# Adaptive-layer-norm causal attention block followed by a top-8 mixture of experts

A Trainium2 kernel in raw Bass, and a series of changes to it. Each change is traced through the code, then its result is given.

The kernel gives each engine its own instruction stream and orders the streams with counting semaphores. For each batch the tensor engine transposes the normalised input, projects q, k and v, and computes causal scores in chunks that rotate through PSUM banks 4 to 6, while the vector engine reduces the row maxima and the scalar engine computes the exponentials. Rounds are pipelined: the round of batch `it` also finishes attention, output projection, residual, router and slot assignment for batch `it - 1`. After the rounds, the vector engine steps through the experts from inputs loaded by the sync engine. Most experts' outputs are accumulated into DRAM sums by indirect DMAs from GpSimd, and the `OWN` experts' outputs are split into a high and a low part on chip together with a token-match matrix.

## The inputs

The reference program's inputs, by name, type and shape:

~~~text
L0_attn_x: float32 [4, 256, 256]
L0_attn_Wq: float32 [256, 256]
L0_attn_bq: float32 [256]
L0_attn_Wk: float32 [256, 256]
L0_attn_bk: float32 [256]
L0_attn_Wv: float32 [256, 256]
L0_attn_bv: float32 [256]
L0_attn_Wo: float32 [256, 256]
L0_attn_bo: float32 [256]
L0_ffn_router_weight: float32 [64, 256]
L0_ffn_gate_up_proj: float32 [64, 256, 192]
L0_ffn_down_proj: float32 [64, 96, 256]
L0_c: float32 [4, 256]
L0_wmod: float32 [256, 1536]
~~~

## The kernel

This version passes the check below. Parts that the changes do not touch are left out, as marked.

~~~python
import concourse.bass as bass
from concourse import mybir
from contextlib import ExitStack
def adaln_moe_program(nc, x, wqkvT, bias, woT, routerT, gate_up, down, cond, wmod,
                      rope, consts, token_ids, token_row, out):
    FP32, BF16, FP16 = mybir.dt.float32, mybir.dt.bfloat16, mybir.dt.float16
    I32, U32, FP32R = mybir.dt.int32, mybir.dt.uint32, mybir.dt.float32r
    ACT, ALU, AX = mybir.ActivationFunctionType, mybir.AluOpType, mybir.AxisListType
    B, S, H = x.shape
    P = 128
    TPB = S // P
    HC = H // P
    NH = 16
    D = H // NH
    E, _, GU = gate_up.shape
    I = GU // 2
    K = 8
    CAP = 128
    TOK = B * S
    SLOTS = E * CAP
    ROW = H + 4
    NACC = 3
    RING = 16
    SPREAD = tuple(range(8, 58, 7))
    OWN = SPREAD + tuple(range(E - 4, E))
    ADDED = tuple(e for e in range(E) if e not in OWN)
    NADD = len(ADDED)
    NPICK = len(OWN)
    NSPREAD = len(SPREAD)
    QUARTER = TOK // 4
    LOW_BITS = 12
    CUTS = 4
    ACCROWS = TOK + CAP
    EW = HC * (GU + 1) + H
    EARLY = 32
    GRP = 8
    SCALE = 1.0 / float(D) ** 0.5
    EPS = 1e-5
    FAR = -3.0e38
    BIGSLOT = 2 * SLOTS
    BEHIND = (6, 7)
    SCATTERED = K * (B * TPB - 1) - len(BEHIND)
    slot_rows = nc.dram_tensor("slot_rows", [SLOTS, ROW], FP32, kind="Internal").ap()
    sums = [nc.dram_tensor(f"sum{a}", [ACCROWS, H], FP32, kind="Internal").ap() for a in range(NACC)]
    mod_dram = nc.dram_tensor("mod_rows", [B, 2 * H], FP32, kind="Internal").ap()
    ctx = ExitStack()
    with ctx:
        def sb(name, shape, dt=FP32):
            return ctx.enter_context(nc.sbuf_tensor(name, shape, dt))
        def sem(name):
            return ctx.enter_context(nc.semaphore(name))
# ... lines 52 to 62 left out
        NXE = 8
# ... lines 64 to 90 left out
        SC = TPB * S - P
# ... lines 92 to 111 left out
        q_split = scratch([TPB, NH, 4, D], FP16)
        k_split = scratch([TPB, NH, 4, D], FP16)
        wqkv_sb = scratch([HC, 3 * H])
        AFTER_PV = 5
        AFTER_O = 8
        AFTER_RESIDUAL = 11
        AFTER_QK = 19
        ANYTIME = 28
        at = EARLY * EW + 3 * 512 + TPB * NH * 32
        before = region(arena, at, at + NH * S // 4)
        bias_p = before([3, P], BF16, parts=4 * H // P)
        at += NH * S // 4 + 512
        before = region(arena, at, at + TPB * H)
        bias_f = before([2, P], parts=4 * H // P)
        at += TPB * H + 2 * HC * S + HC * H + 3 * H
        before = region(arena, at, at + 2 * 4 * SC)
        wmod_sb = before([HC, 6 * H])
        early = region(stage, 0, stage.shape[1])
        rope_sb = sb("rope_sb", [P, TPB, 2, D])
        kz = sb("kz", [P, NH, S], FP16)
        kz_part = [kz[:, 2 * n:2 * n + 2, :].bitcast(FP32).rearrange("p a d -> p (a d)") for n in range(8)]
        ye_ring = [ye_more[:, n, :] for n in range(5)] + kz_part[4:8] + kz_part[0:4]
        ye_ring += [rows[:, t, 0:H] for t in range(TPB)] + [zero_row[:, 0:H]]
        sent = early([2, TPB, ROW])
        sent_idx = early([2, TPB, K], U32)
        rows2 = early([TPB, ROW])
        slot_idx2 = early([TPB, K], U32)
        ident16 = early([P], FP16)
        identb = early([P], BF16)
        maskb = early([P], BF16)
        maskTb = early([P], BF16)
        prefixb = early([P], BF16)
        onesb = sb("onesb", [P, P], BF16)[:, :]
        pickb = early([NH, P], BF16)
        ones3 = early([P], BF16, parts=3)
        bias3 = early([4 * H], BF16, parts=3)
        condT = sb("condT", [P, 4, HC, B])
        modT = sb("modT", [P, 4, B])
        modT2 = sb("modT2", [P, 4, B])
        stats = sb("stats", [P, B * TPB, 6])
        mv1 = sb("mv1", [P, B * TPB, 2])
        neg_mean = sb("neg_mean", [P, B * TPB])
        dump = h2T
        rs1 = sb("rs1", [P, 4, B * TPB])
        mv2 = sb("mv2", [P, TPB, 2])
        rs2 = sb("rs2", [P, 4, TPB])
        rmax = sb("rmax", [P, TPB, NH])
        negr = early([TPB, NH])
        neg2 = early([TPB, P // NH, NH], BF16)
        negT = early([S], BF16)
        rden = sb("rden", [P, TPB, NH])
        logit = early([TPB, E])
        logit_rep = early([TPB, E])
        top8 = sb("top8", [P, TPB, K])
        exp8 = sb("exp8", [P, TPB, K])
        sum8 = sb("sum8", [P, TPB])
        sel = early([TPB, E], BF16)
        seen = early([TPB + 1, E], BF16)
        code = early([2, TPB, E])
        code8 = sb("code8", [P, TPB, K])
        slot_idx = sb("slot_idx", [P, TPB, K], U32)
        bank = [ctx.enter_context(nc.psum_tensor(f"bank{i}", [P, 512], FP32)) for i in range(8)]
        bank16 = [b[:, :].bitcast(FP16) for b in bank]
# ... lines 175 to 294 left out
        def picked(n, c0, c1):
            return own[n][:, c0:c1]
        def own_high(n):
            return own[n][:, TOK:TOK + H]
        def own_low(n):
            return own[n][:, TOK + H:TOK + 2 * H]
        def sum_of(i):
            return i % NACC
        def adds_before(i, a):
            return sum(1 for n in range(i) if sum_of(n) == a)
        fold_order = sorted(range(NACC), key=lambda a: max(i for i in range(NADD) if sum_of(i) == a))
        whole = fold_order[0]
        def late_bank(b, t):
            return bank[b + t][:, 0:H] if b == B - 1 else bank[b][:, t * H:(t + 1) * H]
        ALL = range(TPB)
        chunks = [(g, 0, 4, 0) for g in range(4)] + [(g, i0, 2, 1) for g in range(4) for i0 in (0, 2)]
        def back_bank(what, alt):
            return bank[{"attT": (6, 3), "o": (7, 1, 0), "h2T": (0, 2), "router": (7, 1)}[what][alt]]
        def probs_last(n):
            return last_probs[:, n % 3, :]
        def tiles(ts):
            return slice(ts[0], ts[-1] + 1)
        def own_rows(b):
            return isinstance(b, int) and b == B - 2
        def rows_of(b):
            return rows2 if own_rows(b) else rows
        def slots_of(b):
            return slot_idx2 if own_rows(b) else slot_idx
        def wait_rows_free(eng, b):
            eng.wait_ge(g_free, (1, 2, 1, 3)[b] if isinstance(b, int) else b + 1)
        def router_column(k, e0, e1):
            c = k * (GU + 1) + GU
            return expert_w[:, e0:e1, c:c + 1]
        def router_entries(k, e0, e1):
            return router_sb[:, k, e0:e1].rearrange("p (e o) -> p e o", o=1)
        r2 = rope2.rearrange("p (t h) -> p t h", t=TPB)
        def rope_part(t, n):
            return (rope1[:, t, n * H:(n + 1) * H].rearrange("p (h o d) -> p h o d", h=NH, o=1)
                    .broadcast_to([P, NH, 2, D]))
# ... lines 334 to 336 left out
            def link(ins):
                n[0] += 1
                ins.then_inc(chain, 1)
                eng.wait_ge(chain, n[0])
            def clear():
                eng.sem_clear(chain)
                n[0] = 0
            return link, clear
        @block.sync
        def _(sp):
# ... lines 347 to 372 left out
            def fill_slots(n):
                sp.dma_start(slot_rows[n * 1024:(n + 1) * 1024, :].rearrange("(e c) r -> c e r", c=CAP),
                             zero_row[:, None, :].broadcast_to([P, 8, ROW])).then_inc(s_fill, 16)
# ... lines 376 to 413 left out
            def load_eight(i):
                for j in range(GRP):
                    load_slots(i, j, False)
            for e in range(GRP, 6 * GRP):
# ... lines 418 to 420 left out
                if e in token_behind:
                    c = token_behind[e]
                    sp.dma_start(token_sb[:, c:c + QUARTER],
                                 token_row[:, c:c + QUARTER].broadcast_to([P, QUARTER])).then_inc(s_tr, 16)
            with sp.Fori(6, E // GRP) as i:
                load_eight(i)
# ... lines 427 to 437 left out
        def _(pool):
# ... lines 439 to 467 left out
            nc.gpsimd.tensor_copy(prefixb, cst[:, 3 * P:4 * P])
            nc.gpsimd.tensor_copy(pickb[:, :, :], cst[:, 4 * P:4 * P + NH, None].broadcast_to([P, NH, P])).then_inc(g_csts, 1)
            pool.wait_ge(s_w2, 32)
            for k in range(HC):
# ... lines 472 to 553 left out
            def add_expert(i, e):
# ... lines 555 to 557 left out
                if adds_before(i, a):
                    pool.wait_ge(added[a], 16 * adds_before(i, a))
                    pool.indirect_dma_start(sums[a], where, ye_ring[i % RING], None,
                                            compute_op=ALU.add).then_inc(added[a], 16)
                else:
                    pool.indirect_dma_start(sums[a], where, ye_ring[i % RING], None).then_inc(added[a], 16)
            for i, e in enumerate(ADDED):
                add_expert(i, e)
        @block.scalar
        def _(act):
# ... lines 568 to 571 left out
            def rstd_guess(rs):
                link(nc.scalar.activation(rs[:, 1, :], rs[:, 0, :], ACT.Ln))
                return nc.scalar.activation(rs[:, 2, :], rs[:, 1, :], ACT.Exp, scale=-0.5)
# ... lines 575 to 577 left out
            def front(it):
                act.wait_ge(p_xnT, it + 1)
                for k in range(HC):
                    nc.scalar.activation(h1T[:, k, :], bank[3][:, k * S:(k + 1) * S], ACT.Identity,
                                         bias=modT[:, k, bass.ts(it, 1)], scale=modT[:, 2 + k, bass.ts(it, 1)]).then_inc(a_h1T, 1)
            def high(it, t):
                act.wait_ge(v_rope, TPB * it + t + 1)
                nc.scalar.activation(q_split[:, t, :, 0:2, :], rope_part(t, 0), ACT.Copy).then_inc(a_hi, 1)
                nc.scalar.activation(k_split[:, t, :, 0::2, :], rope_part(t, 1), ACT.Copy).then_inc(a_hi, 1)
            def softmax(b, it):
                n = 0
                for g in range(4):
                    if g >= 2:
                        act.wait_ge(p_pv, 4 * b + g - 1)
                    for part in range(3):
                        act.wait_ge(p_s2, 12 * b + n + 1)
                        dst = probT[:, g % 2, part * 512:(part + 1) * 512]
                        nc.scalar.activation(dst, bank[4 + n % 3][:, :], ACT.Exp, scale=SCALE).then_inc(a_exp, 1)
                        n += 1
                    if it is not None and g in (1, 2):
                        high(it, g - 1)
                    if g >= 2:
                        half = g - 2
                        act.wait_ge(p_pv, 4 * b + 2 * half + 2)
                        nc.scalar.activation(att_sb[:, half, :], bank[7][:, :], ACT.Copy).then_inc(a_att, 1)
            def v_copy(it):
                act.wait_ge(p_v, TPB * (it + 1))
                nc.scalar.activation(v_aug[:, :, :, 0:D], bank[3][:, :].rearrange("p (t h d) -> p t h d", t=TPB, h=NH),
                                     ACT.Copy).then_inc(a_vaug, 1)
            def k_copy(it, t):
                act.wait_ge(p_qkT, 4 * it + 2 * t + 2)
                src = bank16[(0, 3)[t]].rearrange("p (g q) -> p g q", q=P)
                for half in range(2):
                    r = slice(64 * half, 64 * half + 64)
                    nc.scalar.activation(kz[r, half::2, t * P:(t + 1) * P], src[r, :, :], ACT.Copy).then_inc(a_kT, 1)
            def att_copy(ts, n, alt):
# ... lines 614 to 617 left out
            def rstd(ts, n):
                act.wait_ge(v_x2, n)
                rstd_guess(rs2[:, :, tiles(ts)]).then_inc(a_rs2, 1)
# ... lines 621 to 642 left out
            def negs(it):
                act.wait_ge(p_negT, it + 1)
                nc.scalar.activation(negT, bankb[0][:, 0:S], ACT.Copy).then_inc(a_negT, 1)
# ... lines 646 to 674 left out
            def last_exp(n):
                if n >= 3:
                    act.wait_ge(p_pv, 4 * (B - 1) + (n - 2 if n < 8 else 5 + (n - 7) // 2))
                act.wait_ge(p_s2, 12 * (B - 1) + n + 1)
                nc.scalar.activation(probs_last(n), bank[1 + n % 2 if n < 4 else 4 + n % 3][:, :], ACT.Exp,
                                     scale=SCALE).then_inc(a_exp, 1)
# ... lines 681 to 762 left out
            def high_of_own(n):
                act.wait_ge(v_cut, n + 1)
                nc.scalar.activation(own_high(n), own_cut[:, n % CUTS, :], ACT.Copy).then_inc(a_high, 1)
            for s in range(E + 3):
                expert_steps(s // GRP, s % GRP, s < GRP, s >= E)
# ... lines 768 to 772 left out
        def _(pe):
            mm = nc.tensor.matmul
            def keep_warm(n, idle=bank[0]):
                for _ in range(n):
                    mm(idle[:, :], onesb, onesb[:, None, :].broadcast_to([P, 4, P]), start=True, stop=True)
# ... lines 778 to 799 left out
            def front(it):
                if not isinstance(it, int) or it > 0:
                    pe.wait_ge(a_kT, 2 * TPB * it)
                pe.wait_ge(v_xn, it + 1)
                for t in range(TPB):
                    for k in range(HC):
                        last = nc.tensor.transpose(bank[3][:, k * S + t * P:k * S + (t + 1) * P],
                                                   xn[:, t, k * P:(k + 1) * P], ident)
                last.then_inc(p_xnT, 1)
            def qkv(it, t, what=(0, 1)):
                pe.wait_ge(a_h1T, HC * (it + 1))
                for n in what:
                    dst, c0, c1 = ((bank[1 + t][:, :], 0, 2 * H), (bank[3][:, t * H:(t + 1) * H], 2 * H, 3 * H))[n]
                    for k in range(HC):
                        mm(dst, h1T[:, k, t * P:(t + 1) * P], wqkv_sb[:, k, c0:c1], start=k == 0, stop=False)
                    if isinstance(it, int) and it == 0 and t == 0:
                        pe.wait_ge(s_b3, 48)
                    mm(dst, ones3, bias3[:, c0:c1], start=False, stop=True).then_inc((p_qkv, p_v)[n], 1)
            def split_transposes(it, t):
                pe.wait_ge(v_split, TPB * it + t + 1)
                if t == 1:
                    pe.wait_ge(a_vaug, it + 1)
                for src, bk in ((q_split, (1, 2)[t]), (k_split, (0, 3)[t])):
                    flat = src[:, t, :, :, :].rearrange("p h a c -> p (h a c)")
                    for g in range(NH // 2):
                        last = nc.tensor.transpose(bank16[bk][:, g * P:(g + 1) * P], flat[:, g * P:(g + 1) * P], ident16)
                    last.then_inc(p_qkT, 1)
            def scores_for_max(it, n0, n1, b):
                for n in range(n0, n1):
                    g, i0, nh, qt = chunks[n]
                    if n in (0, 4):
                        pe.wait_ge(v_qT, TPB * it + qt + 1)
                        pe.wait_ge(a_kT, 2 * (TPB * it + qt + 1))
                    heads = groups[g][i0:i0 + nh]
                    bk = bank[4 + n % 3]
                    if n >= 3:
                        pe.wait_ge(v_max, 12 * it + n - 2)
                    w = (qt + 1) * P
                    view = bk[:, 0:len(heads) * w].rearrange("p (h k) -> p h k", k=w)
                    mm(view[:, :, w - P:w], identb, maskb[:, None, :].broadcast_to([P, len(heads), P]),
                       start=True, stop=False, skip_group_check=True)
                    for i, h in enumerate(heads):
                        last = mm(view[:, i, :], qT[:, h // 2, qt * P:(qt + 1) * P], kz[:, h, 0:w],
                                  start=False, stop=i == len(heads) - 1, skip_group_check=True)
                    last.then_inc(p_s1, 1)
            def neg_transposes(it):
                pe.wait_ge(v_neg, it + 1)
                if not isinstance(it, int) or it > 0:
                    pe.wait_ge(a_rows, it)
# ... lines 849 to 888 left out
            def att_transposes(b):
                pe.wait_ge(a_att, 2 * b + 2)
                for t in range(TPB):
                    for g in range(4):
                        last = nc.tensor.transpose(bank[4 + t][:, g * P:(g + 1) * P],
                                                   att_sb[:, g // 2, (g % 2) * S + t * P:(g % 2) * S + (t + 1) * P], ident)
                    last.then_inc(p_attq, 1)
            def out_transposes(b, ts, alt):
                for t in ts:
                    pe.wait_ge(v_att, TPB * b + t + 1)
                    for k in range(HC):
                        last = nc.tensor.transpose(back_bank("attT", alt)[:, k * S + t * P:k * S + (t + 1) * P],
                                                   att_tok[:, t, k * P:(k + 1) * P], ident)
                last.then_inc(p_attT, 1)
            def o_proj(ts, n, alt, signal=p_o):
                pe.wait_ge(a_attT, n)
                for t in ts:
                    dst = back_bank("o", alt)[:, t * H:(t + 1) * H]
                    for k in range(HC):
                        mm(dst, attT[:, k, t * P:(t + 1) * P], wo_sb[:, k, :], start=k == 0, stop=False)
                    last = mm(dst, ones3, bias3[:, 3 * H:4 * H], start=False, stop=True)
                last.then_inc(signal, 1)
            def h2_transposes(b, ts, n, alt):
                for t in ts:
                    pe.wait_ge(a_xn2, TPB * b + t + 1)
                    for k in range(HC):
                        last = nc.tensor.transpose(back_bank("h2T", alt)[:, k * S + t * P:k * S + (t + 1) * P],
                                                   r2[:, t, k * P:(k + 1) * P], ident)
                last.then_inc(p_h2T, 1)
            def rows_transposes(ts, alt):
                for t in ts:
                    for k in range(HC):
                        last = nc.tensor.transpose(back_bank("h2T", alt)[:, t * H + k * P:t * H + (k + 1) * P],
                                                   h2T[:, k, t * P:(t + 1) * P], ident)
                last.then_inc(p_rows, 1)
            def router(ts, n, alt):
                pe.wait_ge(a_h2T, HC * n)
                for t in ts:
                    for k in range(HC):
                        last = mm(back_bank("router", alt)[:, t * E:(t + 1) * E], h2T[:, k, t * P:(t + 1) * P],
                                  router_sb[:, k, :], start=k == 0, stop=k == HC - 1)
                last.then_inc(p_log, 1)
            def ranks(ts, n, alt):
                pe.wait_ge(v_sel, n)
                for t in ts:
                    dst = back_bank("router", alt)[:, 256 + t * E:256 + (t + 1) * E]
                    mm(dst, prefixb, sel[:, t, :], start=True, stop=False)
                    last = mm(dst, onesb, seen[:, t, :], start=False, stop=True)
                last.then_inc(p_cum, 1)
            def one_round(it):
                b = it - 1
                attend(b)
                split_transposes(it, 0)
                att_transposes(b)
                split_transposes(it, 1)
                out_transposes(b, ALL, 0)
                scores_for_max(it, 0, 2, b)
                o_proj((0,), it, 2, p_o_front)
                o_proj((1,), it, 0)
                front(it + 1)
                scores_for_max(it, 2, 5, b)
                qkv(it + 1, 0, (0,))
                scores_for_max(it, 5, 6, b)
                qkv(it + 1, 0, (1,))
                scores_for_max(it, 6, 7, b)
                h2_transposes(b, ALL, it, 0)
                scores_for_max(it, 7, 9, b)
                router(ALL, it, 0)
                rows_transposes(ALL, 0)
                scores_for_max(it, 9, 11, b)
                qkv(it + 1, 1, (0,))
                ranks(ALL, it, 0)
                scores_for_max(it, 11, 12, b)
                qkv(it + 1, 1, (1,))
                neg_transposes(it)
            def last_scores(n):
                g, t, kt = (n, 0, 0) if n < 4 else ((n - 4) // 2, 1, n % 2)
                if 2 <= n < 4:
                    pe.wait_ge(a_exp, 12 * (B - 1) + n - 1)
                elif n >= 7:
                    pe.wait_ge(a_exp, 12 * (B - 1) + n - 2)
                view = bank[1 + n % 2 if n < 4 else 4 + n % 3][:, :].rearrange("p (h q) -> p h q", q=P)
                if t == kt:
                    mm(view, identb, maskTb[:, None, :].broadcast_to([P, 4, P]),
                       start=True, stop=False, skip_group_check=True)
                for i, h in enumerate(groups[g]):
                    mm(view[:, i, :], kz[:, h, kt * P:(kt + 1) * P], qT[:, h // 2, t * P:(t + 1) * P],
                       start=t != kt and i == 0, stop=False, skip_group_check=True)
                    last = mm(view[:, i, :], pickb[:, h, :], negT[:, t * P:(t + 1) * P],
                              start=False, stop=i == 3, skip_group_check=True)
                last.then_inc(p_s2, 1)
            def last_values(t, g):
                pe.wait_ge(a_exp, 12 * (B - 1) + (g + 1 if t == 0 else 2 * g + 6))
                for kt in range(t + 1):
                    slot = probs_last(g if t == 0 else 4 + 2 * g + kt)
                    for i, h in enumerate(groups[g]):
                        last = mm(bank[(3, 2)[t]][32 * i:32 * i + 32, g * P:(g + 1) * P], v_aug[:, kt, h, :],
                                  slot[:, i * P:(i + 1) * P], start=kt == 0, stop=kt == t, skip_group_check=True)
# ... lines 987 to 993 left out
            def last_neg_transposes(t):
                pe.wait_ge(v_neg, B + t)
                if t == 1:
                    pe.wait_ge(a_rows, B - 1)
                nc.tensor.transpose(bankb[(3, 0)[t]][:, t * P:(t + 1) * P],
                                    neg2[:, t, :, :].rearrange("p c h -> p (c h)"), identb).then_inc(p_negT, 1)
            def last_round():
                it, b = B - 1, B - 2
# ... lines 1002 to 1177 left out
        def _(dve):
            link, clear = linker(dve, vch)
            V = nc.vector
            V.memset(onesb, 1.0).then_inc(v_ones, 1)
            dve.wait_ge(a_tanh, 1)
            link(V.scalar_tensor_tensor(condT[:, 2, :, :], condT[:, 1, :, :], 1.0, condT[:, 0, :, :], ALU.add, ALU.mult))
            V.tensor_scalar(condT[:, 3, :, :], condT[:, 2, :, :], 0.5, None, ALU.mult).then_inc(v_silu, 1)
            def statistics(n0, n1):
                for n in range(n0, n1):
# ... lines 1187 to 1203 left out
            def modulation_columns():
# ... lines 1205 to 1213 left out
                V.scalar_tensor_tensor(g, mod_t[:, 1, :, :], 0.25, mod_t[:, 0, :, :], ALU.max,
                                       ALU.mult).then_inc(v_mod, 1)
            def normalise(it):
                for t in range(TPB):
                    n = TPB * it + t
                    ins = V.tensor_scalar(xn[:, t, :], x_sb[:, n, :], mv1[:, n, 0:1], rs1[:, 3, bass.ts(n, 1)],
                                          ALU.subtract, ALU.mult)
                    if t == TPB - 1:
                        ins.then_inc(v_xn, 1)
                    else:
                        link(ins)
            def rope_tile(it, t):
                dve.wait_ge(p_qkv, TPB * it + t + 1)
                qk = bank[1 + t][:, :]
                pairs = qk.rearrange("p (m i two) -> p m i two", i=D // 2, two=2)
                r2 = rope2.rearrange("p (m i two) -> p m i two", i=D // 2, two=2)
                heads = 2 * NH
                cos = rope_sb[:, t, 0, None, :].broadcast_to([P, heads, D])
                sin = rope_sb[:, t, 1, :].rearrange("p (i two) -> p i two", two=2)
                link(V.tensor_tensor(rope1[:, t, :].rearrange("p (m d) -> p m d", d=D),
                                     qk.rearrange("p (m d) -> p m d", d=D), cos, ALU.mult))
                for o in range(2):
                    link(V.tensor_tensor(r2[:, :, :, o], pairs[:, :, :, 1 - o],
                                         sin[:, None, :, o].broadcast_to([P, heads, D // 2]), ALU.mult))
                V.tensor_tensor(rope1[:, t, :], rope1[:, t, :], rope2, ALU.add).then_inc(v_rope, 1)
                dve.wait_ge(v_rope, TPB * it + t + 1)
            def low(it, t):
                dve.wait_ge(a_hi, 2 * (TPB * it + t + 1))
                link(V.tensor_tensor(q_split[:, t, :, 2:4, :], rope_part(t, 0), q_split[:, t, :, 0:2, :], ALU.subtract))
                V.tensor_tensor(k_split[:, t, :, 1::2, :], rope_part(t, 1), k_split[:, t, :, 0::2, :],
                                ALU.subtract).then_inc(v_split, 1)
            def q_copy(it, t):
                dve.wait_ge(p_qkT, 4 * it + 2 * t + 1)
                src = bank16[(1, 2)[t]].rearrange("p (g q) -> p g q", q=P)
                V.tensor_copy(qT[:, :, t * P:(t + 1) * P], src).then_inc(v_qT, 1)
            def maxima(it, n0, n1):
                for n in range(n0, n1):
                    g, i0, nh, qt = chunks[n]
                    par, half = g // 2, g % 2
                    dve.wait_ge(p_s1, 12 * it + n + 1)
                    w = (qt + 1) * P
                    src = bank[4 + n % 3][:, 0:nh * w].rearrange("p (h k) -> p h k", k=w)
                    h0 = par + 8 * half + 2 * i0
                    V.tensor_reduce(rmax[:, qt, h0:h0 + 2 * nh - 1:2], src, AX.X, ALU.max).then_inc(v_max, 1)
            def split_maxima(it, ts=range(TPB)):
                dve.wait_ge(v_max, 12 * it + (12 if ts[-1] else 4))
                a = slice(ts[0], ts[-1] + 1)
                link(V.tensor_scalar(negr[:, a, :], rmax[:, a, :], -1.0, None, ALU.mult))
                link(V.tensor_copy(neg2[:, a, 0, :], negr[:, a, :]))
                V.tensor_tensor(neg2[:, a, 1, :], negr[:, a, :], neg2[:, a, 0, :], ALU.subtract).then_inc(v_neg, 1)
            def attention_out(b, ts, banks):
                for t in ts:
                    dve.wait_ge(p_attq, TPB * b + t + 1)
                    src = bank[banks[t]][:, :].rearrange("p (m c) -> p m c", c=32)
                    link(V.reciprocal(rden[:, t, :], src[:, :, D]))
                    dst = att_tok[:, t, :].rearrange("p (m par d) -> p par m d", par=2, d=D)
                    V.tensor_tensor(dst, src[:, :, 0:D].rearrange("p (par m) d -> p par m d", par=2),
                                    rden[:, t, :].rearrange("p (par m o) -> p par m o", par=2, o=1).broadcast_to([P, 2, NH // 2, D]),
                                    ALU.mult).then_inc(v_att, 1)
            def residual(b, ts, n, alt):
                dve.wait_ge(p_o, n)
                dve.wait_ge(s_mb, 48)
                for_all = tiles(ts)
                xb = x_sb[:, bass.ds(TPB * b + ts[0], len(ts)), :]
                link(V.tensor_tensor(r2[:, for_all, :], back_bank("o", alt)[:, :].rearrange("p (t h) -> p t h", t=TPB)[:, for_all, :],
                                     mrow(b, ts), ALU.mult))
                link(V.tensor_tensor(xb, xb, r2[:, for_all, :], ALU.add))
                for t in ts:
# ... lines 1282 to 1285 left out
            def residual_by_tile(b, n, banks):
                dve.wait_ge(s_mb, 48)
                for t, done in ((0, p_o_front), (1, p_o)):
                    dve.wait_ge(done, n)
                    xt = x_sb[:, bass.ds(TPB * b + t, 1), :]
                    rt = r2[:, t:t + 1, :]
                    ot = back_bank("o", banks[t])[:, t * H:(t + 1) * H].rearrange("p (t h) -> p t h", t=1)
                    link(V.tensor_tensor(rt, ot, gaB[:, bass.ds(b, 1), :], ALU.mult))
                    link(V.tensor_tensor(xt, xt, rt, ALU.add))
                    link(V.bn_stats(stats[:, t, :], x_sb[:, TPB * b + t, :]))
                for t in ALL:
                    link(V.bn_aggr(mv2[:, t, :], stats[:, t, :]))
                V.tensor_scalar(rs2[:, 0, :], mv2[:, :, 1], EPS, None, ALU.add).then_inc(v_x2, 1)
            def finish_rstd(ts, n):
                a = tiles(ts)
                dve.wait_ge(a_rs2, n)
                refine(rs2[:, :, a])
                V.scalar_tensor_tensor(rs2[:, 1, a], mv2[:, a, 0], -1.0, rs2[:, 3, a], ALU.mult, ALU.mult).then_inc(v_nm, 1)
            def picks(b, ts, n, alt):
                a = tiles(ts)
                wait_rows_free(dve, b)
                dve.wait_ge(p_log, n)
                lg = back_bank("router", alt)[:, 0:TPB * E].rearrange("p (t e) -> p t e", t=TPB)
                if not isinstance(n, int):
                    link(V.tensor_copy(logit[:, a, :], lg[:, a, :]))
                    lg = logit
                for t in ts:
                    link(V.max(top8[:, t, :], lg[:, t, :]))
                for t in ts:
                    link(V.match_replace(logit_rep[:, t, :], top8[:, t, :], lg[:, t, :], FAR))
                last = V.tensor_tensor(sel[:, a, :], lg[:, a, :], logit_rep[:, a, :], ALU.not_equal)
                if len(ts) == TPB:
                    link(last)
                    last = V.tensor_tensor(seen[:, 1, :], seen[:, 0, :], sel[:, 0, :], ALU.add)
                last.then_inc(v_sel, 1)
                V.tensor_scalar(rows_of(b)[:, a, H:H + 1], top8[:, a, 0:1], -1.0, None, ALU.mult).then_inc(v_top, 1)
                dve.wait_ge(v_sel, n)
                if ts == (0,):
                    link(V.tensor_tensor(seen[:, 1, :], seen[:, 0, :], sel[:, 0, :], ALU.add))
                base = cst[:, None, 4 * P + NH:4 * P + NH + E].broadcast_to([P, len(ts), E])
                link(V.tensor_tensor(code[:, 1, a, :], sel[:, a, :], base, ALU.mult))
            def slots(b, ts, n, alt):
                a = tiles(ts)
                dve.wait_ge(p_cum, n)
                rank = back_bank("router", alt)[:, 256:256 + TPB * E].rearrange("p (t e) -> p t e", t=TPB)[:, a, :]
                link(V.scalar_tensor_tensor(code[:, 0, a, :], rank, -1.0, code[:, 1, a, :], ALU.mult, ALU.add))
                V.scalar_tensor_tensor(code[:, 0, a, :], rank, float(CAP), code[:, 0, a, :], ALU.is_le, ALU.mult).then_inc(v_rank, 1)
                dve.wait_ge(v_rank, n + 1)
                if len(ts) == TPB:
                    link(V.tensor_tensor(seen[:, 0, :], seen[:, TPB - 1, :], sel[:, TPB - 1, :], ALU.add))
                for t in ts:
                    link(V.max(code8[:, t, :], code[:, 0, t, :]))
                dve.wait_ge(a_sum, TPB * b + ts[-1] + 1)
                link(V.reciprocal(rows_of(b)[:, a, H + 1], sum8[:, a]))
                for t in ts:
                    V.tensor_scalar(slots_of(b)[:, t, :], code8[:, t, :], -1.0, float(BIGSLOT), ALU.mult, ALU.add).then_inc(v_slot, 1)
            def n_chain():
                return chain_count[0]
            chain_count = [0]
            plain_link, plain_clear = link, clear
            def link(ins):
                chain_count[0] += 1
                plain_link(ins)
            def clear():
                chain_count[0] = 0
                plain_clear()
            def mrow(b, ts):
                ga = last_ga if isinstance(b, int) and b == B - 1 else gaB[:, bass.ts(b, 1), :]
                return ga.broadcast_to([P, len(ts), H])
            normalise(0)
            modulation_front()
            V.memset(seen[:, :, :], 0.0).then_inc(v_rank, 1)
            dve.wait_ge(v_rank, 1)
            link(V.memset(neg2[:, :, :, :], 0.0))
            dve.wait_ge(s_x, 16)
            statistics(TPB, 2 * TPB)
# ... lines 1362 to 1369 left out
            refine(rs1[:, :, TPB:2 * TPB])
            normalise(1)
            q_copy(0, 1)
            maxima(0, 0, 4)
            modulation_columns()
            dve.wait_ge(a_stat, 2)
            V.tensor_scalar(rs1[:, 0, 2 * TPB:], mv1[:, 2 * TPB:, 1], EPS, None, ALU.add).then_inc(v_var1, 1)
            maxima(0, 4, 12)
            split_maxima(0)
            dve.wait_ge(a_rs1, 3)
            refine(rs1[:, :, 2 * TPB:])
            def one_round(it):
                b = it - 1
                rope_tile(it, 0)
                rope_tile(it, 1)
                low(it, 0)
                low(it, 1)
                normalise(it + 1)
                q_copy(it, 0)
                attention_out(b, ALL, (4, 5))
                q_copy(it, 1)
                maxima(it, 0, 2)
                residual_by_tile(b, it, (2, 0))
                maxima(it, 2, 3)
                finish_rstd(ALL, it)
                maxima(it, 3, 9)
                picks(b, ALL, it, 0)
                maxima(it, 9, 12)
                split_maxima(it)
                slots(b, ALL, it, 0)
            def last_joined_round():
                it, b = B - 1, B - 2
                rope_tile(it, 0)
                rope_tile(it, 1)
                low(it, 0)
                low(it, 1)
                q_copy(it, 0)
                attention_out(b, ALL, (4, 5))
                q_copy(it, 1)
                maxima(it, 0, 2)
                residual_by_tile(b, it, (0, 1))
                maxima(it, 2, 3)
                finish_rstd(ALL, it)
                maxima(it, 3, 4)
                split_maxima(it, (0,))
                maxima(it, 4, 7)
                picks(b, ALL, it, 0)
                slots(b, ALL, it, 0)
                maxima(it, 7, 12)
                split_maxima(it, (1,))
            with dve.Fori(1, B - 1) as it:
# ... lines 1421 to 1437 left out
            def expert_steps(s):
                j, first, last_ = s % GRP, s < GRP, s >= E
                if not last_:
                    dve.wait_ge(xe_ld[j], 16 * (s // GRP) + 16)
                    V.tensor_copy(meta[:, 0:3, s:s + 1],
                                  xe[:, j, H:H + 3].rearrange("p (c o) -> p c o", o=1)).then_inc(v_meta, 1)
                if not (first and j < 1) and not (last_ and j > 0):
                    q = (j - 1) % GRP
                    gu = bank[2 + q % 2]
                    dve.wait_ge(a_w, s)
                    if not (first and j < 3):
                        dve.wait_ge(p_hidT, s - 2)
                    link(V.scalar_tensor_tensor(hid0[:, q % 2, :], tanhg[:, q % 2, :], 1.0, gu[:, 0:I], ALU.add, ALU.mult))
                    V.scalar_tensor_tensor(hid[:, q % 2, :], hid0[:, q % 2, :], 0.5, gu[:, I:GU],
                                           ALU.mult, ALU.mult).then_inc(v_hid, 1)
                if not (first and j < 3):
                    e, q = s - 3, (j - 3) % GRP
                    dve.wait_ge(p_ye, e + 1)
                    dve.wait_ge(a_w, e + 1)
                    if e in OWN:
                        dst = own_ye[:, OWN.index(e) % CUTS, :]
                    else:
                        i = ADDED.index(e)
                        dst = ye_ring[i % RING]
                        if i >= RING:
                            a = sum_of(i - RING)
                            dve.wait_ge(added[a], 16 * adds_before(i - RING + 1, a))
                    V.tensor_scalar(dst, bank[6 + q % 2][:, 0:H], gatew[:, q:q + 1], meta[:, 1, e:e + 1],
                                    ALU.mult, ALU.mult).then_inc(v_ye, 1)
            def token_of_slot(n):
                e = OWN[n]
                dve.wait_ge(v_meta, e + 1)
                link(V.tensor_copy(token_f[:, n:n + 1], meta[:, 2, e:e + 1].bitcast(I32)))
            def pick_tokens(n, c0, c1):
                if n == 0:
                    dve.wait_ge(s_tr, 64)
                V.tensor_scalar(picked(n, c0, c1), token_sb[:, c0:c1], token_f[:, n:n + 1], None,
                                ALU.is_equal).then_inc(v_pick, (c1 - c0) // QUARTER)
            def cut_of_own(n):
                dve.wait_ge(v_ye, OWN[n] + 1)
                if n >= CUTS:
                    dve.wait_ge(a_high, n - CUTS + 1)
                V.tensor_tensor(own_cut[:, n % CUTS, :].bitcast(I32), own_ye[:, n % CUTS, :].bitcast(I32),
                                mask.broadcast_to([P, H]), ALU.bitwise_and).then_inc(v_cut, 1)
            def low_of_own(n):
                dve.wait_ge(v_cut, n + 1)
                V.tensor_tensor(own_low(n), own_ye[:, n % CUTS, :], own_cut[:, n % CUTS, :],
                                ALU.subtract).then_inc(v_low, 1)
            link(V.memset(mask, -(1 << LOW_BITS)))
            for s in range(E + 3):
                if s < E and s % RING == 0:
                    clear()
                expert_steps(s)
                for n, e in enumerate(SPREAD):
                    if s == e + 1:
                        token_of_slot(n)
                    elif s == e + 4:
                        cut_of_own(n)
                    elif s == e + 5:
                        low_of_own(n)
                    for c, later in enumerate((2, 6, 7, 8) if n < NSPREAD - 1 else (2, 3, 6, 7)):
                        if s == e + later + (4 if n == 0 else 0):
                            pick_tokens(n, c * QUARTER, (c + 1) * QUARTER)
            for n in range(NSPREAD, NPICK):
                cut_of_own(n)
                token_of_slot(n)
                low_of_own(n)
                pick_tokens(n, 0, TOK)
            def add_sum(b, a):
                dve.wait_ge(sum_ld[a][b], 16)
                return V.tensor_tensor(part[:, whole, b, :, :], part[:, whole, b, :, :], part[:, a, b, :, :], ALU.add)
            def add_late(b):
                dve.wait_ge(p_late, b + 1)
                return V.tensor_tensor(part[:, whole, b, :, :], part[:, whole, b, :, :],
                                       bank[b][:, :].rearrange("p (t h) -> p t h", t=TPB), ALU.add)
            def out_rows(b):
                return x_sb[:, TPB * b:TPB * b + TPB, :]
            def gated(b):
                s0 = part[:, whole, b, :, :]
                link(V.tensor_tensor(s0, s0, gbB[:, b:b + 1, :].broadcast_to([P, TPB, H]), ALU.mult))
                return V.tensor_tensor(out_rows(b), out_rows(b), s0, ALU.add)
            def gated_late(b):
                dve.wait_ge(p_late, b + 1)
                for t in range(TPB):
                    link(V.tensor_tensor(late_t[:, t, :], late_bank(b, t), gbB[:, b, :], ALU.mult))
                return V.tensor_tensor(out_rows(b), out_rows(b), late_t[:, :, :], ALU.add)
            a0, a1, a2 = fold_order
# ... lines 1525 to 1538 left out
def kernel(**inputs):
# ... lines 1540 to 1544 left out
    B, S, H = a["attn_x"].shape
    D, P, E, CAP = 16, 128, a["ffn_router_weight"].shape[0], 128
# ... lines 1547 to 1580 left out
    args = [nc.dram_tensor(f"in_{n}", v.shape, mybir.dt.from_np(v.dtype), kind="ExternalInput").ap()
            for n, v in arrays.items()]
    args.append(nc.dram_tensor("out_y", (B, S, H), mybir.dt.float32, kind="ExternalOutput").ap())
# ... lines 1584 to 1587 left out
~~~

## The check

Each version is built for the chip and then run in the instruction-level simulator with its race detector on. The run must end, and the outputs must be finite and agree with the reference within bounds. A version can fail by a data race (a PSUM bank conflict among them), a semaphore race, a deadlock, NaN or inf, wrong values, a read of memory that it has not written, or a refusal by the build. The simulator fills memory that was never written with NaN and refuses most reads of bytes that still belong to an earlier tile.

## Change 1, to the kernel above

~~~diff
--- before.py
+++ after.py
@@ -156,7 +156,6 @@
         mv2 = sb("mv2", [P, TPB, 2])
         rs2 = sb("rs2", [P, 4, TPB])
         rmax = sb("rmax", [P, TPB, NH])
-        negr = early([TPB, NH])
         neg2 = early([TPB, P // NH, NH], BF16)
         negT = early([S], BF16)
         rden = sb("rden", [P, TPB, NH])
@@ -594,8 +593,10 @@
                         dst = probT[:, g % 2, part * 512:(part + 1) * 512]
                         nc.scalar.activation(dst, bank[4 + n % 3][:, :], ACT.Exp, scale=SCALE).then_inc(a_exp, 1)
                         n += 1
-                    if it is not None and g in (1, 2):
-                        high(it, g - 1)
+                    if g == 1:
+                        high(it, 0)
+                    elif g == 3:
+                        high(it, 1)
                     if g >= 2:
                         half = g - 2
                         act.wait_ge(p_pv, 4 * b + 2 * half + 2)
@@ -942,20 +943,20 @@
                 att_transposes(b)
                 split_transposes(it, 1)
                 out_transposes(b, ALL, 0)
-                scores_for_max(it, 0, 2, b)
+                scores_for_max(it, 0, 3, b)
                 o_proj((0,), it, 2, p_o_front)
                 o_proj((1,), it, 0)
                 front(it + 1)
-                scores_for_max(it, 2, 5, b)
+                scores_for_max(it, 3, 5, b)
                 qkv(it + 1, 0, (0,))
                 scores_for_max(it, 5, 6, b)
                 qkv(it + 1, 0, (1,))
                 scores_for_max(it, 6, 7, b)
                 h2_transposes(b, ALL, it, 0)
-                scores_for_max(it, 7, 9, b)
+                scores_for_max(it, 7, 10, b)
                 router(ALL, it, 0)
                 rows_transposes(ALL, 0)
-                scores_for_max(it, 9, 11, b)
+                scores_for_max(it, 10, 11, b)
                 qkv(it + 1, 1, (0,))
                 ranks(ALL, it, 0)
                 scores_for_max(it, 11, 12, b)
@@ -1258,9 +1259,9 @@
             def split_maxima(it, ts=range(TPB)):
                 dve.wait_ge(v_max, 12 * it + (12 if ts[-1] else 4))
                 a = slice(ts[0], ts[-1] + 1)
-                link(V.tensor_scalar(negr[:, a, :], rmax[:, a, :], -1.0, None, ALU.mult))
-                link(V.tensor_copy(neg2[:, a, 0, :], negr[:, a, :]))
-                V.tensor_tensor(neg2[:, a, 1, :], negr[:, a, :], neg2[:, a, 0, :], ALU.subtract).then_inc(v_neg, 1)
+                link(V.tensor_scalar(neg2[:, a, 0, :], rmax[:, a, :], -1.0, None, ALU.mult))
+                V.scalar_tensor_tensor(neg2[:, a, 1, :], rmax[:, a, :], -1.0, neg2[:, a, 0, :],
+                                       ALU.mult, ALU.subtract).then_inc(v_neg, 1)
             def attention_out(b, ts, banks):
                 for t in ts:
                     dve.wait_ge(p_attq, TPB * b + t + 1)
@@ -1383,18 +1384,18 @@
                 rope_tile(it, 0)
                 rope_tile(it, 1)
                 low(it, 0)
+                normalise(it + 1)
                 low(it, 1)
-                normalise(it + 1)
                 q_copy(it, 0)
                 attention_out(b, ALL, (4, 5))
                 q_copy(it, 1)
-                maxima(it, 0, 2)
+                maxima(it, 0, 3)
                 residual_by_tile(b, it, (2, 0))
-                maxima(it, 2, 3)
+                maxima(it, 3, 4)
                 finish_rstd(ALL, it)
-                maxima(it, 3, 9)
+                maxima(it, 4, 10)
                 picks(b, ALL, it, 0)
-                maxima(it, 9, 12)
+                maxima(it, 10, 12)
                 split_maxima(it)
                 slots(b, ALL, it, 0)
             def last_joined_round():
~~~

The change drops negr and computes both neg2 parts from rmax, moves high(it, 1) to g == 3 without the None guard, advances normalise(it + 1), and shifts several score and maxima chunks earlier. Two things are to be checked: whether neg2's two parts still sum to the negated rmax, and whether att_copy has read attT out of bank[6] before scores_for_max writes chunk 2 there.

`tensor_scalar` writes -rmax into the BF16 slice `neg2[:, a, 0, :]`, and `link` makes the vector engine wait for it. The `scalar_tensor_tensor` then forms rmax times -1 minus that slice. Arithmetic is FP32 inside the engine and negation is exact, so part 0 has the rounding that copying `negr` gave and part 1 is the same remainder. This place holds.

`out_transposes(b, ALL, 0)` fills `back_bank("attT", 0)`, which is `bank[6]`, and raises `p_attT` for the scalar engine's copy. After that, the tensor engine first waits for that copy in `o_proj`, at `pe.wait_ge(a_attT, n)`. Chunk 2 also goes to `bank[4 + n % 3]`, `bank[6]`, and `scores_for_max(it, 0, 3, b)` now issues it ahead of both `o_proj` calls.

For n = 2 neither the `n in (0, 4)` waits nor the `n >= 3` wait applies, and chunk 0's waits concern qT and kz. No printed wait orders chunk 2's matmuls with the copy's read in this one bank, on the same partitions. The Trainium skill's page "PSUM — Partial Sum Buffer" calls this a bank collision; chunk 2 can also replace attT before it is copied.

Verdict: it fails with a data race.

Result: the version failed with a data race.

~~~text
PsumBankConflict: PSUM bank conflict (core 0): Activation READ(bank6) and the earlier PE WRITE(bank6) both use PSUM bank 6, partitions 0-31, and nothing orders them: the earlier instruction is PE instruction #314 and engine Activation is only synchronized with PE instructions through #299. Two engines may not access one 2048-byte PSUM bank within the same 32-partition quadrant at the same time, reads included and whether or not their bytes overlap (here partitions 0-127 on PE and 0-127 on Activation): the bank is one single-ported RAM per partition and the hardware does not arbitrate. On trn2 the NEFF runs to completion and NRT reports TRAINIUM_NC_ERROR_TYPE_PSUM_COLLISION (NRT_EXEC_COMPLETED_WITH_ERR, code 1004), a colliding read can return corrupted data and a colliding Activation or DVE write is mostly dropped; measured for every pairing of a PE write, an Activation read or write and a DVE read or write in one block, clean across quadrants and across banks. Order the two with a semaphore wait, or put them on different banks. (neuron-cc's scheduler fences such pairs, in a pass concourse does not run; Tile serializes the accesses to each PSUM bank.)
[cut]
~~~

## Change 2, to the kernel above

~~~diff
--- before.py
+++ after.py
@@ -156,7 +156,6 @@
         mv2 = sb("mv2", [P, TPB, 2])
         rs2 = sb("rs2", [P, 4, TPB])
         rmax = sb("rmax", [P, TPB, NH])
-        negr = early([TPB, NH])
         neg2 = early([TPB, P // NH, NH], BF16)
         negT = early([S], BF16)
         rden = sb("rden", [P, TPB, NH])
@@ -594,8 +593,10 @@
                         dst = probT[:, g % 2, part * 512:(part + 1) * 512]
                         nc.scalar.activation(dst, bank[4 + n % 3][:, :], ACT.Exp, scale=SCALE).then_inc(a_exp, 1)
                         n += 1
-                    if it is not None and g in (1, 2):
-                        high(it, g - 1)
+                    if g == 1:
+                        high(it, 0)
+                    elif g == 3:
+                        high(it, 1)
                     if g >= 2:
                         half = g - 2
                         act.wait_ge(p_pv, 4 * b + 2 * half + 2)
@@ -952,10 +953,10 @@
                 qkv(it + 1, 0, (1,))
                 scores_for_max(it, 6, 7, b)
                 h2_transposes(b, ALL, it, 0)
-                scores_for_max(it, 7, 9, b)
+                scores_for_max(it, 7, 10, b)
                 router(ALL, it, 0)
                 rows_transposes(ALL, 0)
-                scores_for_max(it, 9, 11, b)
+                scores_for_max(it, 10, 11, b)
                 qkv(it + 1, 1, (0,))
                 ranks(ALL, it, 0)
                 scores_for_max(it, 11, 12, b)
@@ -1258,9 +1259,9 @@
             def split_maxima(it, ts=range(TPB)):
                 dve.wait_ge(v_max, 12 * it + (12 if ts[-1] else 4))
                 a = slice(ts[0], ts[-1] + 1)
-                link(V.tensor_scalar(negr[:, a, :], rmax[:, a, :], -1.0, None, ALU.mult))
-                link(V.tensor_copy(neg2[:, a, 0, :], negr[:, a, :]))
-                V.tensor_tensor(neg2[:, a, 1, :], negr[:, a, :], neg2[:, a, 0, :], ALU.subtract).then_inc(v_neg, 1)
+                link(V.tensor_scalar(neg2[:, a, 0, :], rmax[:, a, :], -1.0, None, ALU.mult))
+                V.scalar_tensor_tensor(neg2[:, a, 1, :], rmax[:, a, :], -1.0, neg2[:, a, 0, :],
+                                       ALU.mult, ALU.subtract).then_inc(v_neg, 1)
             def attention_out(b, ts, banks):
                 for t in ts:
                     dve.wait_ge(p_attq, TPB * b + t + 1)
~~~

The change drops negr and computes both neg2 parts from rmax, moves high(it, 1) to g == 3 without the None guard, and issues score chunk 9 before router. Two things are to be checked: whether chunk 9's v_max wait is met by maxima that precede the p_log wait in picks, and whether every softmax call passes an it for which high(it, 1) can complete.

Chunk n waits for `v_max` at `12 * it + n - 2`, so chunk 9 needs 12·it + 7: chunks 0 to 6 reduced. The vector engine runs `maxima(it, 3, 9)` before `picks`, which brings `v_max` to 12·it + 9 ahead of the `p_log` wait. Chunk 9 uses `bank[4]`, last filled by chunk 6, while router writes `bank[7]`. Chunk 9 is therefore issued without `p_log`, and router follows it.

`last_exp` and `last_scores` serve batch B - 1 with counts based at `12 * (B - 1)`, which leaves softmax batches 0 to B - 2. Their partners it = b + 1 are the rounds of `dve.Fori(1, B - 1)` and `last_joined_round`, each of which calls `rope_tile` twice and has `low` wait for `a_hi`.

`high(it, 1)` waits for `v_rope` at TPB·it + 2. `rope_tile(it, 1)` raises that before `low(it, 0)`, the round's first wait on `a_hi`, and itself waits on `p_qkv`. At g == 3 softmax also waits for batch b's scores and values from `attend(b)`. The tensor engine needs `low(it, 1)` first in `split_transposes(it, 1)`, behind `attend(b)`, so no circle forms.

Verdict: it passes the check.

Result: the version passed the check.

## Change 3, on top of change 2

~~~diff
--- before.py
+++ after.py
@@ -947,7 +947,7 @@
                 o_proj((0,), it, 2, p_o_front)
                 o_proj((1,), it, 0)
                 front(it + 1)
-                scores_for_max(it, 2, 5, b)
+                scores_for_max(it, 3, 5, b)
                 qkv(it + 1, 0, (0,))
                 scores_for_max(it, 5, 6, b)
                 qkv(it + 1, 0, (1,))
@@ -1384,8 +1384,8 @@
                 rope_tile(it, 0)
                 rope_tile(it, 1)
                 low(it, 0)
+                normalise(it + 1)
                 low(it, 1)
-                normalise(it + 1)
                 q_copy(it, 0)
                 attention_out(b, ALL, (4, 5))
                 q_copy(it, 1)
@@ -1393,9 +1393,9 @@
                 residual_by_tile(b, it, (2, 0))
                 maxima(it, 2, 3)
                 finish_rstd(ALL, it)
-                maxima(it, 3, 9)
+                maxima(it, 3, 10)
                 picks(b, ALL, it, 0)
-                maxima(it, 9, 12)
+                maxima(it, 10, 12)
                 split_maxima(it)
                 slots(b, ALL, it, 0)
             def last_joined_round():
~~~

The change edits the score ranges in the tensor engine's one_round, runs normalise(it + 1) before low(it, 1), and takes maxima chunk 9 before picks. Two things are to be checked: whether front(it) has finished reading xn when normalise(it + 1) writes it, and whether scores_for_max issues each of the twelve chunks once per round, as the p_s1 waits in maxima count them.

`rope_tile(it, 1)` waits for `p_qkv` at TPB·it + 2, raised by `qkv(it, 1, (0,))`. That projection waits for `a_h1T`, which the scalar engine's `front` raises only after `p_xnT`, the signal on the last transpose of `xn`. Matmuls complete in program order, as the Trainium skill's page "TensorE: Matmul & The Clock Gate" states, so the earlier transposes are done too. Both `rope_tile` calls still precede `normalise(it + 1)`, so `xn` is free.

The tensor engine's ranges are now 0–2, 3–5, 5–6, 6–7, 7–10, 10–11 and 11–12. Chunk 2 is missing, so a round raises `p_s1` eleven times, to 12·it + 11. `maxima(it, 2, 3)` waits for 12·it + 3, which chunk 3 supplies, and reduces a `bank[6]` that holds no scores. Each later reduction likewise passes on the following chunk's count.

The reduction of chunk 11 waits for 12·it + 12. By then the tensor engine has issued chunk 11 and stands in `neg_transposes(it)` at `pe.wait_ge(v_neg, it + 1)`. `split_maxima(it)` raises `v_neg`, behind `maxima(it, 10, 12)`. More scores come only in the next round, so neither engine can move: a deadlock.

Verdict: it deadlocks.

Result: the version deadlocked.

~~~text
DeadlockException: Deadlock detected!
simulate(): machine quiescent with 16 timeline(s) still parked — deadlock:
  core 0 I-1070: parked on SemWait { wait: SyncWait { sync_type: semaphore, id: 153, ant_name: Some("neg_max_T"), wait_mode: sem_ge_reg, wait_value: None, wait_reg: Some("Activation_tmp_970") }, receive_overhead_ns: 8 }
  core 0 I-1071: parked on DeviceAcquire { device: Engine { engine: Activation, component: WAIT_STAGE }, role: OTHER, parts: DeviceParts { mask: 65535, mode: 0 } }
  core 0 I-114: parked on SemWait { wait: SyncWait { sync_type: semaphore, id: 147, ant_name: Some("qkT_in_banks"), wait_mode: sem_ge_imm, wait_value: Some(16), wait_reg: None }, receive_overhead_ns: 0 }
[cut]
~~~

## Change 4, on top of change 2

~~~diff
--- before.py
+++ after.py
@@ -1456,7 +1456,7 @@
                     dve.wait_ge(p_ye, e + 1)
                     dve.wait_ge(a_w, e + 1)
                     if e in OWN:
-                        dst = own_ye[:, OWN.index(e) % CUTS, :]
+                        dst = own_ye[:, OWN.index(e) % 3, :]
                     else:
                         i = ADDED.index(e)
                         dst = ye_ring[i % RING]
~~~

The change makes expert_steps choose the own_ye slot of an OWN expert modulo 3 instead of modulo CUTS. Two things are to be checked: whether cut_of_own(n) and low_of_own(n) read the own_ye slot that expert OWN[n] was written to, and whether each slot, those of the last four experts included, is read before another expert's output replaces it.

`cut_of_own(n)` and `low_of_own(n)` read `own_ye[:, n % CUTS, :]` with CUTS = 4, while `dst` now uses `OWN.index(e) % 3`. SPREAD is 8, 15, 22, 29 and so on to 57. For n = 0, 1 and 2 both indices give slots 0, 1 and 2.

Expert 29 has n = 3. At s = 32, where e = s - 3 = 29, `expert_steps` writes its output to slot 0. At s = 33, which is e + 4, `cut_of_own(3)` waits for `v_ye` at 30. That same write raises it, so the wait passes, and the `bitwise_and` reads slot 3. The new index yields only 0, 1 and 2, so slot 3 has received no expert's output, and the read likely takes unwritten memory.

The last four experts have n = 8 to 11 and go to slots 2, 0, 1 and 2. Their cuts stand after the loop, while expert E - 1 is written at s = E + 2 over expert E - 4's output from s = E - 1. That output would be lost before `cut_of_own(8)` runs. This second fault lies far behind step 33, so the read of slot 3 is met first.

Verdict: it reads memory that it has not written, or goes out of bounds.

Result: the version read memory that it had not written, or went out of bounds.

~~~text
RuntimeError: Attempt to read data for sbuf tensor arena (id: 6) accessed memory that's partially uninitialized
~~~

## Change 5, on top of change 2

~~~diff
--- before.py
+++ after.py
@@ -1384,8 +1384,8 @@
                 rope_tile(it, 0)
                 rope_tile(it, 1)
                 low(it, 0)
+                normalise(it + 1)
                 low(it, 1)
-                normalise(it + 1)
                 q_copy(it, 0)
                 attention_out(b, ALL, (4, 5))
                 q_copy(it, 1)
@@ -1393,9 +1393,9 @@
                 residual_by_tile(b, it, (2, 0))
                 maxima(it, 2, 3)
                 finish_rstd(ALL, it)
-                maxima(it, 3, 9)
+                maxima(it, 3, 10)
                 picks(b, ALL, it, 0)
-                maxima(it, 9, 12)
+                maxima(it, 10, 12)
                 split_maxima(it)
                 slots(b, ALL, it, 0)
             def last_joined_round():
@@ -1467,11 +1467,11 @@
                                     ALU.mult, ALU.mult).then_inc(v_ye, 1)
             def token_of_slot(n):
                 e = OWN[n]
+                if n == 0:
+                    dve.wait_ge(s_tr, 16)
                 dve.wait_ge(v_meta, e + 1)
                 link(V.tensor_copy(token_f[:, n:n + 1], meta[:, 2, e:e + 1].bitcast(I32)))
             def pick_tokens(n, c0, c1):
-                if n == 0:
-                    dve.wait_ge(s_tr, 64)
                 V.tensor_scalar(picked(n, c0, c1), token_sb[:, c0:c1], token_f[:, n:n + 1], None,
                                 ALU.is_equal).then_inc(v_pick, (c1 - c0) // QUARTER)
             def cut_of_own(n):
~~~

The change runs normalise(it + 1) before low(it, 1), takes maxima chunk 9 before picks, and replaces the s_tr wait for 64 in pick_tokens with one for 16 in token_of_slot. Two things are to be checked: whether every quarter of token_sb has landed before pick_tokens reads it, and whether chunk 9 can be computed without anything that picks produces.

SP fills `token_sb` with DMAs of QUARTER = TOK // 4 columns, each with `.then_inc(s_tr, 16)`. Four quarters make 64, the count that `pick_tokens` waited for in the version it starts from. `token_of_slot(0)`, at step 9, now waits for 16 instead.

The Trainium skill's page "DMA: Bandwidth & Descriptors" states that a DMA's engines finish independently, and that when DMAs in flight share a semaphore, a later one's increments can fill the count meant for an earlier one. A count of 16 out of 64 thus names no particular quarter: the first load's increments or a later load's can meet it. That is a semaphore race at this wait. `pick_tokens(0, ...)` reads the quarters at steps 14, 18, 19 and 20 with no further wait on `s_tr`. The wait at step 9 comes first.

The tensor engine issues chunk 9 ahead of router, on `v_max` at 12·it + 7. `maxima(it, 3, 10)` reduces it on `p_s1` at 12·it + 10, which chunk 9 itself raises. Neither needs `v_sel` or anything else from `picks`, so that place holds.

Verdict: it fails with a semaphore race.

Result: the version failed with a semaphore race.

~~~text
SemaphoreRace: DVE (I-4722) waits for semaphore $215 token_row_loaded >= 16, which can be met by SP (I-163) (incremented it to 16) and also by SP (I-175) (incremented it to 64): on hardware the wait may pass after either.
~~~
